# A change to a kernel

A Trainium2 kernel in raw Bass. Each change is traced through the code before it is run; then its result is given, and at the end why.

## The inputs

From the reference program:

~~~python
kernel_name = 'mk_adaln_attn_ffn_d2_seqx_r4_0ed9b6'
~~~

The reference program's inputs, by name, type and shape:

~~~text
x: float32 [4, 512, 512]
fside_BxSxS_0: float32 [4, 512, 512]
cond_512: float32 [4, 128]
L0_cond_w: float32 [512]
L0_cond_u: float32 [512]
L0_attn_Wq: float32 [512, 2048]
L0_attn_Wk: float32 [512, 2048]
L0_attn_Wv: float32 [512, 2048]
L0_attn_Wg: float32 [512, 48]
L0_attn_Wo: float32 [2048, 512]
L0_cond2_w: float32 [512]
L0_cond2_u: float32 [512]
L0_ffn_router_w: float32 [8, 512]
L0_ffn_gate_w: float32 [8, 352, 512]
L0_ffn_up_w: float32 [8, 352, 512]
L0_ffn_down_w: float32 [8, 512, 352]
L1_cond_w: float32 [512]
L1_cond_u: float32 [512]
L1_attn_w_attn: float32 [512, 1536]
L1_attn_b_attn: float32 [1536]
L1_attn_w_proj: float32 [512, 512]
L1_attn_b_proj: float32 [512]
L1_cond2_w: float32 [512]
L1_cond2_u: float32 [512]
L1_ffn_W0: float32 [2048, 512]
L1_ffn_bias0: float32 [2048]
L1_ffn_W1: float32 [512, 2048]
L1_ffn_bias1: float32 [512]
~~~

## The kernel

This version passes the check below. Parts that the changes do not touch are left out, as marked.

~~~python
from contextlib import ExitStack
import numpy as np
import concourse.bass as bass
from concourse import mybir
ALU = mybir.AluOpType
ACT = mybir.ActivationFunctionType
AX = mybir.AxisListType.X
F32 = mybir.dt.float32
F16 = mybir.dt.float16
BF16 = mybir.dt.bfloat16
I32 = mybir.dt.int32
P = 128
B, T, C = 4, 512, 512
CC = C // P
TT = T // P
LAYERS = 4
# ... lines 17 to 26 left out
E, I = 8, 352
KI = (I + P - 1) // P
NT = B * TT
SLOT_TILES = NT + E - 1
F = 2048
NF = F // P
WSCALE = 64.0
class Tally:
    def __init__(self, sem, start=0):
        self.sem, self.n, self.base = sem, start, 0
# ... lines 37 to 45 left out
class Core:
    def __init__(self, nc, ctx, dram):
        self.nc, self.ctx, self.d = nc, ctx, dram
    def sem(self, name):
        return self.nc.alloc_semaphore(name=name)
    def scratch(self, name, shape):
        return self.nc.dram_tensor(name, shape, F32).ap()
def constants(k):
    nc, ctx = k.nc, k.ctx
    k.ident = ctx.enter_context(nc.sbuf_tensor("ident", [P, P], F32))
# ... lines 56 to 61 left out
    with nc.Block() as block:
        @block.gpsimd
        def _(pool):
# ... lines 65 to 71 left out
            pool.affine_select(out=k.causal_b[:], in_=k.causal_b[:], compare_op=ALU.is_ge, fill=NEG,
                               base=0, pattern=[[-1, P]], channel_multiplier=1).then_inc(made, 1)
class Wkv:
    def __init__(self, k, ctx, name, tiles, slots, raws=1):
        nc = k.nc
        self.k, self.tiles, self.raws = k, tiles, raws
        def sb(n, s):
            return ctx.enter_context(nc.sbuf_tensor(f"{name}_{n}", s, F32))
# ... lines 80 to 84 left out
        self.nl = [sb(f"nl{i}", [P, 2, T]) for i in range(slots)]
# ... lines 86 to 105 left out
    def act_log(self, act, u, slot, b, n, stores):
# ... lines 107 to 109 left out
        act.activation(self.nl[slot][:, 1, :], self.bwd[:, 0, :], ACT.Ln,
                       scale=self.constant("omd", b, n)).then_inc(self.s["ln"], 1)
# ... lines 112 to 188 left out
def guarded_log(dve, out, la, lsig):
    return dve.scalar_tensor_tensor(out=out, in0=la, scalar=LOG_GUARD, in1=lsig, op0=ALU.max, op1=ALU.add)
def conditioned(dve, out, num, fomd, inverse):
    return dve.scalar_tensor_tensor(out=out, in0=num, scalar=fomd, in1=inverse, op0=ALU.mult, op1=ALU.mult)
def wkv_setup(k):
    nc, d, ctx = k.nc, k.d, k.ctx
    UNITS = CC * LAYERS
    names = ("decay", "omd", "beyond", "eu", "cap", "fomd")
    k.wkv = {n: ctx.enter_context(nc.sbuf_tensor("wk_" + n, [P, B, UNITS], F32)) for n in names}
    with ExitStack() as tmp:
        def sb(n, s):
            return tmp.enter_context(nc.sbuf_tensor("ws_" + n, s, F32))
# ... lines 201 to 204 left out
        less, inv = sb("less", [P, B, UNITS]), sb("inv", [P, B, UNITS])
        loaded, act_step, step = k.sem("ws_loaded"), k.sem("ws_act_step"), Tally(k.sem("ws_dve_step"))
        with nc.Block() as block:
# ... lines 208 to 223 left out
            def _(dve):
                def then(ins):
                    dve.wait_ge(step.sem, step.inc(ins))
# ... lines 227 to 244 left out
                then(dve.tensor_tensor(w["fomd"][:], w["omd"][:],
                                       factor[:].unsqueeze(2).to_broadcast([P, B, UNITS]), ALU.mult))
def layer0_attn(k):
    nc, d = k.nc, k.d
    G = H0 // CC
    with ExitStack() as ctx:
        def sb(n, s, dt=F32):
            return ctx.enter_context(nc.sbuf_tensor("a0_" + n, s, dt))
# ... lines 253 to 303 left out
        wkv = Wkv(k, ctx, "wkv0", 2, PER)
# ... lines 305 to 351 left out
        with nc.Block() as block:
            @block.sync
            def _(sp):
# ... lines 355 to 380 left out
                def zero_slots(it):
                    rows = (SLOT_TILES + 1) * P // (B * CC)
# ... lines 383 to 434 left out
            def _(pool):
                pool.memset(zeros[:], 0.0).then_inc(s["const"], 1)
                pool.memset(wmask[:], 0.0).then_inc(s["const"], 1)
                pool.memset(cmask[:], 0.0).then_inc(s["const"], 1)
                pool.memset(seen[:], 1.0 / BLK).then_inc(s["const"], 1)
                pool.wait_ge(s["const"], 4)
                pool.affine_select(out=wmask[:], in_=wmask[:], compare_op=ALU.is_ge, fill=NEG, base=0,
                                   pattern=[[1, 3 * BLK]], channel_multiplier=-1).then_inc(s["const"], 1)
                pool.wait_ge(s["const"], 5)
                pool.affine_select(out=wmask[:], in_=wmask[:], compare_op=ALU.is_ge, fill=NEG, base=WIN,
                                   pattern=[[-1, 3 * BLK]], channel_multiplier=1).then_inc(s["const"], 1)
                pool.affine_select(out=cmask[:], in_=cmask[:], compare_op=ALU.is_ge, fill=NEG, base=1 - BLK,
                                   pattern=[[P, TT], [-BLK, NBLK]], channel_multiplier=1).then_inc(s["const"], 1)
                pool.affine_select(out=seen[:], in_=seen[:], compare_op=ALU.is_ge, fill=0.0, base=1 - BLK,
                                   pattern=[[P, TT]], channel_multiplier=1).then_inc(s["const"], 1)
# ... lines 450 to 458 left out
                def rope(g, n):
                    pool.wait_ge(s["swapped"], g * 2 + n + 1)
                    pool.tensor_tensor(rb[:, n, :], rb[:, n, :], rot[:, 2 * n + 1, :],
                                       ALU.mult).then_inc(s["roped"], 1)
                    pool.wait_ge(s["cosed"], g * 2 + n + 1)
                    pool.wait_ge(s["roped"], g * 2 + n + 1)
                    pool.tensor_tensor(qk[:, n, :], ra[:, n, :], rb[:, n, :], ALU.add).then_inc(s["q_sb"], 1)
# ... lines 466 to 506 left out
            def _(act):
                def split(g, i):
                    act.wait_ge(s["wraw"], g * 16 + 16)
                    act.activation(wraw[:], wraw[:], ACT.Copy, scale=WSCALE).then_inc(s["w64"], 1)
                    act.wait_ge(s["w64"], g + 1)
                    act.activation(w16[:, i, 0], wraw[:], ACT.Copy).then_inc(s["whi"], 1)
                def sigmoid(out, x, steps, before, done, scale=-1.0):
                    act.activation(out, x, ACT.Exp, scale=scale).then_inc(steps, 1)
                    act.wait_ge(steps, before + 1)
                    act.activation(out, out, ACT.Ln, bias=1.0).then_inc(steps, 1)
                    act.wait_ge(steps, before + 2)
                    act.activation(out, out, ACT.Exp, scale=-1.0).then_inc(done, 1)
                def y_log(n):
                    act.wait_ge(s["x_loaded"], n * 16 + 16)
                    if not (isinstance(n, int) and n == 0):
                        act.wait_ge(s["yf"], n)
                    act.activation(sg[:], xc[:], ACT.Exp, scale=-1.0).then_inc(s["sig_step"], 1)
                    act.wait_ge(s["sig_step"], n + 1)
                    act.activation(sg[:], sg[:], ACT.Ln, bias=1.0).then_inc(s["sig"], 1)
                def y_invert(n):
                    act.wait_ge(s["lsum"], n + 1)
                    act.activation(sg[:], sg[:], ACT.Exp, scale=-1.0).then_inc(s["inv"], 1)
                def y_high(c, n):
                    act.wait_ge(s["yf"], n + 1)
                    act.activation(ynew(0, c, n), yf[:], ACT.Copy).then_inc(s["yhi"], 1)
# ... lines 532 to 534 left out
                act.activation(wg[:], wg[:], ACT.Copy, scale=WSCALE).then_inc(s["wg64"], 1)
                act.wait_ge(s["wg64"], 1)
                act.activation(wg16[:, 0], wg[:], ACT.Copy).then_inc(s["wg_hi"], 1)
                wkv.act_prepare(act, 0, 0, 1)
                for c in range(CC):
# ... lines 540 to 549 left out
                    act.activation(wo_raw[c % 2][:], wo_raw[c % 2][:], ACT.Copy, scale=WSCALE).then_inc(s["wo64"], 1)
                    act.wait_ge(s["wo64"], c + 1)
                    act.activation(wo_part(0, c), wo_raw[c % 2][:], ACT.Copy).then_inc(s["wo_hi"], 1)
                    if c < CC - 1:
                        y_high(c, c)
                def swap(g, n):
                    act.wait_ge(s["cosed"], g * 2 + n + 1)
                    act.activation(rb[0:64, n, :], psq[n][64:P, :], ACT.Copy)
                    act.activation(rb[64:P, n, :], psq[n][0:64, :], ACT.Copy).then_inc(s["swapped"], 1)
                def exps(g):
                    for bank, tiles in BANK_TILES:
                        act.wait_ge(s["nmax"], g * 3 + bank + 1)
                        for j in tiles:
                            act.activation(cols(ps, j), cols(ps, j), ACT.Exp, bias=nmax[:, 0, j:j + 1],
                                           accum_out=sums[:, 1, j:j + 1]).then_inc(s["expd"], 1)
                            act.activation(wcols(ewn, j), wcols(sw, j), ACT.Exp, bias=nmax[:, 1, j:j + 1],
                                           scale=-1.0, accum_out=sums[:, 2, j:j + 1]).then_inc(s["expd"], 1)
                    act.wait_ge(s["cmp_step"], g * CMP_STEPS + 2)
                    act.activation(ec[:], sc2[:], ACT.Exp).then_inc(s["cmp_e"], 1)
                def turn(g, group, i):
                    for m in range(3):
                        act.wait_ge(s["turned"], g * 3 + m + 1)
                        w = 256 if m == 2 else 512
                        act.activation(tt_[:, m, 0:w], ps[m][:, 0:w], ACT.Copy).then_inc(s["t_sb"], 1)
                    act.wait_ge(s["pv"], g + 1)
                    act.wait_ge(s["o_lo"], g)
                    act.activation(of[:], pso[:], ACT.Copy).then_inc(s["of"], 1)
                    act.wait_ge(s["of"], g + 1)
                    act.activation(o_part(group, 0, i), of[:], ACT.Copy).then_inc(s["o_hi"], 1)
                def group(b, c, first, output_before):
                    u, u1 = group_units(b, c)
                    for i in range(G):
# ... lines 582 to 588 left out
                        act.activation(v[:, i % 2].rearrange("p t n -> p (t n)"), psv[:], ACT.Copy,
                                       scale=1.0 / WSCALE).then_inc(s["v_sb"], 1)
# ... lines 591 to 625 left out
            def _(pe):
# ... lines 627 to 697 left out
                def group(b, c, first, output_before):
                    it = b * CC + c
                    og, oc = (it + 1) % 2, (c + (CC - 1)) % CC
                    for i in range(G):
                        g = b * H0 + c * G + i
                        before = output_before or not first
# ... lines 704 to 713 left out
                        if i == 0 and before:
# ... lines 715 to 726 left out
            def _(dve):
                dve.sem_inc(s["acc"], 1)
                def log_sum(n, u):
                    dve.wait_ge(s["sig"], n + 1)
                    dve.wait_ge(wkv.s["ln"], u + 1)
                    guarded_log(dve, sg[:], wkv.nl[0][:, 1, :], sg[:]).then_inc(s["lsum"], 1)
                def condition(n, b, c):
                    dve.wait_ge(s["inv"], n + 1)
                    if not (isinstance(n, int) and n == 0):
                        dve.wait_ge(s["ylo"], n)
                    conditioned(dve, yf[:], wkv.nl[0][:, 0, :], wkv.constant("fomd", b, c * LAYERS),
                                sg[:]).then_inc(s["yf"], 1)
                wkv.dve_prepare(dve, 0, 0, 0)
                for c in range(CC):
                    wkv.dve_sums(dve, c, 0, c * LAYERS)
                    wkv.join(dve, c, 0, 0)
                    wkv.dve_prepare(dve, c + 1, *((0, (c + 1) * LAYERS) if c + 1 < CC else (1, 0)))
# ... lines 744 to 746 left out
                dve.wait_ge(s["const"], 8)
                dve.wait_ge(s["rot"], 16)
                def gates(b):
# ... lines 750 to 753 left out
                    dve.tensor_tensor(gate[:, :, 0, :], gate[:, :, 0, :],
                                      seen[:].unsqueeze(1).to_broadcast([P, H0, TT]), ALU.mult).then_inc(s["gates"], 1)
                def rope(g, n):
                    dve.wait_ge(s["qproj"], g * 2 + n + 1)
                    dve.wait_ge(s["q_sb"], g * 2)
                    dve.tensor_tensor(ra[:, n, :], psq[n][:], rot[:, 2 * n, :], ALU.mult).then_inc(s["cosed"], 1)
                def sum_keys(g):
                    dve.wait_ge(s["q_sb"], g * 2 + 2)
                    dve.tensor_reduce(ksum[:], qk[:, 1, :].rearrange("p (m n) -> p m n", n=BLK), AX,
                                      ALU.add).then_inc(s["ksum"], 1)
                def softmax(b, g, h, between):
                    c = g * CMP_STEPS
                    for bank, tiles in BANK_TILES:
                        dve.wait_ge(s["scores"], g * 3 + bank + 1)
                        for j in tiles:
                            dve.tensor_reduce(nmax[:, 0, j:j + 1], cols(ps, j), AX, ALU.max, negate=True)
                            i = dve.tensor_tensor_reduce(out=wcols(sw, j), in0=win(ps, j), in1=wcols(wmask, j),
                                                         scale=-1.0, scalar=3.0e38, op0=ALU.add, op1=ALU.min,
# ... lines 772 to 774 left out
                    dve.scalar_tensor_tensor(
                        out=sc[:], in0=pso[:, 0:TT * NBLK].rearrange("p (t m) -> p t m", t=TT),
                        scalar=1.0 / BLK, in1=cmask[:], op0=ALU.mult, op1=ALU.add).then_inc(s["sc"], 1)
# ... lines 778 to 784 left out
                    dve.tensor_reduce(sums[:, 0, :], ec[:], AX, ALU.add).then_inc(s["cmp_step"], 1)
# ... lines 786 to 790 left out
                    dve.tensor_tensor(coef[:], rsum[:], gate[:, bass.ds(h, 1)].rearrange("p a k t -> p (a k) t"),
                                      ALU.mult).then_inc(s["cmp_step"], 1)
                    dve.wait_ge(s["cmp_step"], c + 5)
                    dve.tensor_tensor(pc[:], ec[:], coef[:, 0, :].unsqueeze(2).to_broadcast([P, TT, NBLK]),
                                      ALU.mult).then_inc(s["coef"], 1)
                    dve.wait_ge(s["coef"], g + 1)
                    for n, j in enumerate((3, 2, 1, 0)):
                        dve.scalar_tensor_tensor(
# ... lines 799 to 801 left out
                            op0=ALU.mult, op1=ALU.add).then_inc(s["p_step"], 1)
                    rope(g + 1, 1)
                    for n, j in enumerate((3, 2, 1, 0)):
                        dve.wait_ge(s["p_step"], g * TT + n + 1)
                        dve.scalar_tensor_tensor(out=win(pt, j), in0=wcols(ewn, j), scalar=coef[:, 2, j:j + 1],
                                                 in1=win(pt, j), op0=ALU.mult, op1=ALU.add).then_inc(s["p"], 1)
                def output(group, co, loads):
                    dve.wait_ge(s["out_ps"], group * CC + co + 1)
                    dve.wait_ge(s["acc_loaded"], loads * 16)
                    dve.scalar_tensor_tensor(out=acc[:, co, :], in0=psg[:], scalar=1.0 / WSCALE, in1=acc[:, co, :],
                                             op0=ALU.mult, op1=ALU.add).then_inc(s["acc"], 1)
                def group(b, c, first, output_before):
                    u, u1 = group_units(b, c)
                    bn, it = (b + 1) % B, b * CC + c
                    for i in range(G):
# ... lines 817 to 819 left out
                        if i == 0 and leading(b, first):
                            wkv.dve_forward(dve, u, bn, c * LAYERS)
                        if i == 1 and leading(b, first):
                            for m in range(2):
                                wkv.dve_backward(dve, u, bn, c * LAYERS, m)
                        if i == 2:
                            wkv.dve_forward(dve, u1, b, c * LAYERS + 1)
                        if i == 2 and not final(b):
                            dve.wait_ge(wkv.s["num"], u + 1)
                            condition((b + 1) * CC + c, bn, c)
                        if i == 3:
                            for m in range(2):
                                wkv.dve_backward(dve, u1, b, c * LAYERS + 1, m)
                        def between():
                            if i == 0 and (output_before or not first):
                                output(it - 1, 0, b * CC if first else b * CC + CC)
                            if i == 1:
                                wkv.dve_prepare(dve, u1, *unit_of(b, c, 1))
                            if i == 3 and not final(b):
                                wkv.dve_prepare(dve, u + 2, *unit_of(b, c, PER))
                            rope(g + 1, 0)
                        if i and (output_before or not first):
                            output(it - 1, i, b * CC if first else b * CC + CC)
                        sum_keys(g)
                        softmax(b, g, c * G + i, between)
                        if i == 1 and not final(b):
                            log_sum((b + 1) * CC + c, u)
                rope(0, 0)
                rope(0, 1)
                run(dve, group, lambda: [output(B * CC - 1, co, B * CC) for co in range(CC)])
class ExpertWeights:
    def __init__(self, k, ctx):
        self.gate_up = ctx.enter_context(k.nc.sbuf_tensor("gate_up", [P, E, 2, CC, I], F32))
        self.down = ctx.enter_context(k.nc.sbuf_tensor("down", [P, E, KI, C], F32))
        self.loaded = [k.sem(f"expert_loaded{e}") for e in range(E)]
def moe_and_attention(k):
    with ExitStack() as ctx:
        w = ExpertWeights(k, ctx)
        moe_route(k, w)
        moe_experts(k, w)
    with ExitStack() as ctx:
        w = Layer1Weights(k, ctx)
        moe_combine(k, w)
        layer1_attn(k, w)
def moe_route(k, w):
    nc, d = k.nc, k.d
    with ExitStack() as ctx:
# ... lines 867 to 875 stand in the diff
        first = sb("first", [P, E])
        best = sb("best", [P, NT])
        diff = sb("diff", [P, NT])
# ... lines 879 to 884 stand in the diff
        base = sb("base", [P, E])
# ... lines 886 to 928 stand in the diff
                for i in range(NT):
                    pool.indirect_dma_start(d["slot_x"], bass.IndirectOffsetOnAxis(ap=k.slot[:, i:i + 1], axis=0),
                                            rows[:, i, :], None).then_inc(s["scattered"], 16)
                pool.wait_ge(s["scattered"], 16 * NT)
# ... lines 933 to 994 stand in the diff
                def wide(a, n=E):
                    return a.unsqueeze(2).to_broadcast([P, a.shape[1], n])
                then(m)
                dve.tensor_tensor(diff[:], top[:, :, 1], top[:, :, 0], ALU.subtract).then_inc(s["math"], 1)
# ... lines 999 to 1009 stand in the diff
                dve.wait_ge(s["sums"], 1)
                then(dve.tensor_copy(count[:], pss[:, NT * E:NT * E + E]))
                then(dve.tensor_tensor(over, wide(count[:], NT), steps[:], ALU.is_gt))
                then(dve.tensor_reduce(tiles[:], over, AX, ALU.add))
# ... lines 1014 to 1020 stand in the diff
                dve.tensor_copy(k.slot[:], slotf[:]).then_inc(s["slots"], 1)
                then(dve.tensor_tensor(past, tile_no[:], ends[:].unsqueeze(1).to_broadcast([P, SLOT_TILES, E]),
                                       ALU.is_ge))
                then(dve.tensor_reduce(expertf[:], past, AX, ALU.add))
                then(dve.tensor_scalar(expertf[:], expertf[:], float(E - 1), None, ALU.min))
                then(dve.tensor_copy(k.tile_expert[:], expertf[:]))
def moe_experts(k, w):
    nc, d = k.nc, k.d
    with ExitStack() as ctx:
        def sb(n, s, dt=F32):
            return ctx.enter_context(nc.sbuf_tensor("me_" + n, s, dt))
        xin = sb("xin", [P, 2, C])
        xT = sb("xT", [P, 2, C])
        sg = sb("sg", [P, I])
        gs = sb("gs", [P, I])
        a = sb("a", [P, 2, KI * P])
        aT = sb("aT", [P, KI * P])
        yo = sb("yo", [P, 2, C])
        psx = ctx.enter_context(nc.psum_tensor("pse_x", [P, 512], F32))
        psg = ctx.enter_context(nc.psum_tensor("pse_g", [P, 512], F32))
        psu = ctx.enter_context(nc.psum_tensor("pse_u", [P, 512], F32))
        psa = ctx.enter_context(nc.psum_tensor("pse_a", [P, 512], F32))
        psd = ctx.enter_context(nc.psum_tensor("pse_d", [P, 512], F32))
        s = {n: k.sem("me_" + n) for n in (
            "experts", "x0", "x1", "x_ps", "xT", "gate", "up", "sig_step", "sig", "gated", "a", "a_pad", "a_ps", "aT", "down", "y", "stored0",
            "stored1")}
        last = SLOT_TILES - 1
        LAYER = 2
        UNITS = B * CC
        SCANS = 3
        wkv = Wkv(k, ctx, "wkv2", 2, 2, raws=2)
        def scans(j):
            return range(min((j - 1) * SCANS, UNITS * 4), min(j * SCANS, UNITS * 4))
        def unit(u):
            return u // CC, u % CC * LAYERS + LAYER
        with nc.Block() as block:
            @block.sync
            def _(sp):
                def load(j):
                    if j >= 2:
                        sp.wait_ge(s["x_ps"], j - 1)
                    sp.dma_start(xin[:, j % 2, :], d["slot_x"][j * P:(j + 1) * P, :]).then_inc(s[f"x{j % 2}"], 16)
                def store(j):
                    sp.wait_ge(s["y"], j + 1)
                    sp.dma_start(d["slot_y"][j * P:(j + 1) * P, :], yo[:, j % 2, :]).then_inc(s[f"stored{j % 2}"], 16)
                load(0)
                load(1)
                for j in range(SLOT_TILES):
                    if j + 2 <= SLOT_TILES:
                        load(j + 2)
                    store(j)
                for i in range(2):
                    sp.wait_ge(s[f"stored{i}"], 16 * ((SLOT_TILES + 1 - i) // 2))
            @block.gpsimd
            def _(pool):
                for e in range(E):
# ... lines 1077 to 1085 left out
            def _(pe):
                pe.wait_ge(s["a_pad"], 1)
                def turn_x(j):
# ... lines 1089 to 1092 left out
                    for c in range(CC):
                        mm = pe.transpose(psx[:, c * P:(c + 1) * P], xin[:, i, c * P:(c + 1) * P], k.ident[:])
                    mm.then_inc(s["x_ps"], 1)
                def gate_up(j):
                    e = pe.value_load(k.tile_expert[0:1, j:j + 1], min_val=0, max_val=E - 1)
                    pe.wait_ge(s["experts"], e + 1)
                    pe.wait_ge(s["xT"], j + 1)
                    for n, (ps, done) in enumerate(((psg, "gate"), (psu, "up"))):
                        for c in range(CC):
                            mm = pe.matmul(ps[:, 0:I], xT[:, j % 2, c * P:(c + 1) * P],
                                           w.gate_up[:, bass.ds(e, 1), n, c, :].rearrange("p a n -> p (a n)"),
                                           start=c == 0, stop=c == CC - 1)
                        mm.then_inc(s[done], 1)
                def turn_a(j):
                    pe.wait_ge(s["a"], j + 1)
                    for c in range(KI):
                        mm = pe.transpose(psa[:, c * P:(c + 1) * P], a[:, j % 2, c * P:(c + 1) * P], k.ident[:])
                    mm.then_inc(s["a_ps"], 1)
                def down(j):
                    e = pe.value_load(k.tile_expert[0:1, j:j + 1], min_val=0, max_val=E - 1)
# ... lines 1113 to 1115 left out
                    for c in range(KI):
                        mm = pe.matmul(psd[:], aT[:, c * P:(c + 1) * P],
                                       w.down[:, bass.ds(e, 1), c, :].rearrange("p a n -> p (a n)"),
# ... lines 1119 to 1123 left out
                for j in range(1, SLOT_TILES):
# ... lines 1125 to 1131 left out
            def _(act):
                def take_x(j):
                    act.wait_ge(s["x_ps"], j + 1)
                    act.activation(xT[:, j % 2, :], psx[:], ACT.Copy).then_inc(s["xT"], 1)
                def sigmoid(j):
# ... lines 1137 to 1139 left out
                    act.activation(sg[:], psg[:, 0:I], ACT.Exp, scale=-1.0).then_inc(s["sig_step"], 1)
                    act.wait_ge(s["sig_step"], j * 2 + 1)
                    act.activation(sg[:], sg[:], ACT.Ln, bias=1.0).then_inc(s["sig_step"], 1)
                    act.wait_ge(s["sig_step"], j * 2 + 2)
                    act.activation(sg[:], sg[:], ACT.Exp, scale=-1.0).then_inc(s["sig"], 1)
# ... lines 1145 to 1159 left out
                for j in range(1, SLOT_TILES):
# ... lines 1161 to 1167 left out
            def _(dve):
                dve.memset(a[:], 0.0).then_inc(s["a_pad"], 1)
                dve.wait_ge(s["a_pad"], 1)
                def mul(j):
                    dve.wait_ge(s["sig"], j + 1)
                    dve.tensor_tensor(gs[:], sg[:], psg[:, 0:I], ALU.mult).then_inc(s["gated"], 1)
                    dve.wait_ge(s["gated"], j + 1)
                    dve.wait_ge(s["up"], j + 1)
                    dve.tensor_tensor(a[:, j % 2, 0:I], gs[:], psu[:, 0:I], ALU.mult).then_inc(s["a"], 1)
# ... lines 1177 to 1210 left out
def moe_combine(k, w):
    nc, d = k.nc, k.d
    with ExitStack() as ctx:
        def sb(n, s, dt=F32):
            return ctx.enter_context(nc.sbuf_tensor("mc_" + n, s, dt))
        got = sb("got", [P, NT, C])
        yw = sb("yw", [P, 2, C])
        xt = sb("xt", [P, 2, CC, T])
        ps = [ctx.enter_context(nc.psum_tensor(f"psc_{i}", [P, 512], F32)) for i in range(2)]
        s = {n: k.sem("mc_" + n) for n in ("x0", "x1", "weighted", "turned", "x2", "stored")}
        gathered = [k.sem(f"mc_gathered{b}") for b in range(B)]
        with nc.Block() as block:
# ... lines 1223 to 1233 left out
            def _(sp):
                for b in range(B):
                    if b >= 2:
                        sp.wait_ge(s["stored"], 16 * (b - 1))
                    sp.dma_start(xt[:, b % 2], d["x1"][b].rearrange("c p n -> p c n")).then_inc(s[f"x{b % 2}"], 16)
                    if b >= 1:
                        sp.wait_ge(s["x2"], TT * b)
                        sp.dma_start(d["x2"][b - 1].rearrange("c p n -> p c n"), xt[:, (b - 1) % 2]).then_inc(s["stored"], 16)
                sp.wait_ge(s["x2"], TT * B)
                sp.dma_start(d["x2"][B - 1].rearrange("c p n -> p c n"), xt[:, (B - 1) % 2]).then_inc(s["stored"], 16)
# ... lines 1244 to 1254 left out
            def _(dve):
                def weigh(i):
# ... lines 1257 to 1259 left out
                    dve.tensor_scalar(yw[:, i % 2, :], got[:, i, :], k.weight[:, i:i + 1], None,
                                      ALU.mult).then_inc(s["weighted"], 1)
                weigh(0)
                for i in range(NT):
# ... lines 1264 to 1270 left out
                    dve.tensor_tensor(x, ps[i % 2][:].rearrange("p (c n) -> p c n", c=CC), x, ALU.add).then_inc(s["x2"], 1)
class Layer1Weights:
    def __init__(self, k, ctx):
        def sb(n, s, dt=F32):
            return ctx.enter_context(k.nc.sbuf_tensor("w1_" + n, s, dt))
# ... lines 1276 to 1280 left out
        self.s = {n: k.sem("w1_" + n) for n in ("raw0", "raw1", "w64", "whi", "wlo")}
    def act_split(self, act):
# ... lines 1283 to 1291 left out
        for n in range(CC):
            act.wait_ge(s[f"raw{n % 2}"], (n // 2 + 1 + (n % 2 == 0)) * 16)
            src = self.raw[:, n % 2]
            act.activation(src, src, ACT.Copy, scale=WSCALE).then_inc(s["w64"], 1)
            act.wait_ge(s["w64"], n + 1)
            act.activation(self.w16[:, 0, n], src, ACT.Copy).then_inc(s["whi"], 1)
            load(n + 2)
        act.activation(self.wp[:], self.wp[:], ACT.Copy, scale=WSCALE).then_inc(s["w64"], 1)
        act.wait_ge(s["w64"], CC + 1)
        act.activation(self.wp16[:, 0], self.wp[:], ACT.Copy).then_inc(s["whi"], 1)
# ... lines 1302 to 1309 left out
def layer1_attn(k, w):
    nc, d = k.nc, k.d
    with ExitStack() as ctx:
        def sb(n, s, dt=F32):
            return ctx.enter_context(nc.sbuf_tensor("a1_" + n, s, dt))
# ... lines 1315 to 1345 left out
        s = {n: k.sem("a1_" + n) for n in (
# ... lines 1347 to 1349 left out
        SCALE = float(np.float32(1.0) / np.sqrt(np.float32(D1)))
        PARTS = ((0, 0), (0, 1), (1, 0))
        wkv = Wkv(k, ctx, "wkv3", 1, 1)
# ... lines 1353 to 1362 left out
        with nc.Block() as block:
            @block.sync
            def _(sp):
                def xg(b, c, n):
                    x = d["x2"][bass.ds(b, 1), c].rearrange("a p n -> (a p) n")
                    nl = d["numlog"][2, bass.ds(b, 1), c].rearrange("a p m n -> (a p) m n")
                    if not (isinstance(n, int) and n == CC):
                        sp.wait_ge(s["yf"], n)
                    sp.dma_start(xc[:], x).then_inc(s["x_loaded"], 16)
                    sp.dma_start(nlc[:], nl).then_inc(s["x_loaded"], 16)
# ... lines 1373 to 1403 left out
                sp.dma_start(nl0[:], d["numlog"][2, 0].rearrange("c p m n -> p c m n")).then_inc(s["first_nl"], 16)
# ... lines 1405 to 1416 left out
                sp.wait_ge(s["x_loaded"], 32 * (B * CC + AHEAD + 1 - CC))
# ... lines 1418 to 1453 left out
            def _(act):
                def y_log(n, side):
# ... lines 1456 to 1458 left out
                    else:
                        x = xc[:]
                        act.wait_ge(s["x_loaded"], n * 32 - 32 * (CC - 1))
# ... lines 1462 to 1470 left out
                def take_q(n, q):
                    act.wait_ge(s["qproj"], n + 1)
                    act.activation(qk16[:, 0, 0], psp[:], ACT.Identity, bias=bq[:, q:q + 1], scale=SCALE / WSCALE)
                    act.activation(qkf[:, 0], psp[:], ACT.Identity, bias=bq[:, q:q + 1],
                                   scale=SCALE / WSCALE).then_inc(s["q"], 1)
                def take_k(n, q):
                    act.wait_ge(s["kproj"], n + 1)
                    act.activation(qk16[:, 1, 0], psp[:], ACT.Identity, bias=bqk[:, 1, q:q + 1], scale=1.0 / WSCALE)
                    act.activation(qkf[:, 1], psp[:], ACT.Identity, bias=bqk[:, 1, q:q + 1],
                                   scale=1.0 / WSCALE).then_inc(s["k"], 1)
# ... lines 1481 to 1486 left out
                def exps(h, i):
                    for bank, tiles in BANK_TILES:
                        act.wait_ge(s["nmax"], h * 3 + bank + 1)
                        for j in tiles:
                            act.activation(cols(ef[:, i % 2], j), cols(ps[i % 2], j), ACT.Exp,
                                           bias=nmax[:, i % 2, j:j + 1],
# ... lines 1493 to 1673 left out
            def _(dve):
                def numlog(n):
# ... lines 1676 to 1780 left out
def layer1_ffn(k):
    nc, d = k.nc, k.d
    with ExitStack() as ctx:
        def sb(n, s, dt=F32):
            return ctx.enter_context(nc.sbuf_tensor("f_" + n, s, dt))
# ... lines 1786 to 1793 left out
        xt = sb("xt", [P, 2, CC, T])
        nl = sb("nl", [P, CC, 2, T])
# ... lines 1796 to 1811 left out
        with nc.Block() as block:
# ... lines 1813 to 1848 left out
            def _(act):
# ... lines 1850 to 1865 left out
                def gelu(b, n):
                    act.wait_ge(s["hid"], b * NF + n + 1)
                    act.activation(h[:, n, :], psh[n % 4][:], ACT.Gelu, bias=b0[:, n:n + 1],
                                   scale=1.0 / WSCALE).then_inc(s["gelu"], 1)
                def outputs(b):
                    for co in range(CC):
# ... lines 1872 to 1874 left out
                        act.activation(e16[:, co % 2, :], pse[co % 2][:], ACT.Identity, bias=b1[:, co:co + 1],
                                       scale=1.0 / WSCALE).then_inc(s["e16"], 1)
# ... lines 1877 to 1928 left out
            def _(dve):
# ... lines 1930 to 1934 left out
                def condition(b, first):
# ... lines 1936 to 1940 left out
                    for c in range(CC):
                        dve.wait_ge(s["inv"], b * CC + c + 1)
                        fomd = k.wkv["fomd"][:, b:b + 1, c * LAYERS + 3] if isinstance(b, int) else \
# ... lines 1944 to 1967 left out
def rotation():
    half = D0 // 2
    inv = np.float32(1.0) / np.float32(10000.0) ** (np.arange(half, dtype=np.float32) / np.float32(half))
# ... lines 1971 to 1973 left out
    scale = np.float32(D0 ** -0.5)
# ... lines 1975 to 1977 left out
def layouts(i):
    a = {n: np.asarray(v) for n, v in i.items()}
    def rows(w):
# ... lines 1981 to 2033 left out
~~~

## The check

Each version is built for the chip and then run in the instruction-level simulator with its race detector on. The run must end, and the outputs must be finite and agree with the reference within bounds. A version can fail by a data race, a semaphore race, a deadlock, NaN or inf, wrong values, a read of memory that it has not written, or a refusal by the build. The simulator fills memory that was never written with NaN and refuses most reads of bytes that still belong to an earlier tile.

## Change 1, to the kernel above

~~~diff
--- before.py
+++ after.py
@@ -867,9 +867,8 @@
         def sb(n, s, dt=F32):
             return ctx.enter_context(nc.sbuf_tensor("mr_" + n, s, dt))
         wr = sb("wr", [P, CC, E])
-        xt = sb("xt", [P, CC, T])
+        xt = sb("xt", [P, 2, CC, T])
         nl = sb("nl", [P, CC, 2, T])
-        yt = sb("yt", [P, CC, T])
         rows = sb("rows", [P, NT, C])
         logits = sb("logits", [P, NT, E])
         top = sb("top", [P, NT, 8])
@@ -879,6 +878,7 @@
         ones = sb("ones", [P, P])
         prior = sb("prior", [P, P])
         steps = sb("steps", [P, E, NT])
+        going = sb("going", [P, E, NT])
         tiles = sb("tiles", [P, E])
         count = sb("count", [P, E])
         ends = sb("ends", [P, E])
@@ -886,43 +886,49 @@
         slotf = sb("slotf", [P, NT])
         tile_no = sb("tile_no", [P, SLOT_TILES, E])
         expertf = sb("expertf", [P, SLOT_TILES])
-        spare = xt[:].rearrange("p c n -> p (c n)")
+        spare = xt[:, 0].rearrange("p c n -> p (c n)")
         def after_loads(lo, n, m):
             return spare[:, lo:lo + n * m].rearrange("p (n m) -> p n m", m=m)
-        pick, onehot, place = (after_loads(i * 256, NT, E) for i in range(3))
-        before, past, over = after_loads(768, NT + 1, E), after_loads(1024, SLOT_TILES, E), after_loads(1280, E, NT)
-        psr = ctx.enter_context(nc.psum_tensor("psr_l", [P, 512], F32))
-        pst = [ctx.enter_context(nc.psum_tensor(f"psr_t{i}", [P, 512], F32)) for i in range(2)]
+        pick, place = after_loads(0, NT, E), after_loads(256, NT, E)
+        chosen, upto, over = (after_loads(i * 256, E, NT) for i in range(2, 5))
+        onehot = chosen.rearrange("p e t -> p t e")
+        past = after_loads(1280, SLOT_TILES, E)
+        psr = [ctx.enter_context(nc.psum_tensor(f"psr_l{i}", [P, 512], F32)) for i in range(2)]
+        pst = [ctx.enter_context(nc.psum_tensor(f"psr_t{i}", [P, 512], F32)) for i in range(TT)]
         pss = ctx.enter_context(nc.psum_tensor("psr_s", [P, 512], F32))
         s = {n: k.sem("mr_" + n) for n in (
             "router", "x_loaded", "const", "sig_step", "sig", "lsum", "inv", "y", "logits_ps", "logits", "rows_ps",
             "rows", "math", "sums", "exp", "slots", "scattered")}
+        nl_loaded = [k.sem(f"mr_nl_loaded{c}") for c in range(CC)]
         with nc.Block() as block:
             @block.sync
             def _(sp):
                 sp.dma_start(wr[:], d["router"]).then_inc(s["router"], 16)
                 for b in range(B):
-                    if b:
-                        sp.wait_ge(s["sig"], b * CC)
-                    sp.dma_start(xt[:], d["x1"][b].rearrange("c p n -> p c n")).then_inc(s["x_loaded"], 16)
-                    if b:
-                        sp.wait_ge(s["y"], b * CC)
-                    sp.dma_start(nl[:], d["numlog"][1, b].rearrange("c p m n -> p c m n")).then_inc(s["x_loaded"], 16)
+                    if b >= 2:
+                        sp.wait_ge(s["rows_ps"], (b - 1) * TT)
+                    sp.dma_start(xt[:, b % 2], d["x1"][b].rearrange("c p n -> p c n")).then_inc(s["x_loaded"], 16)
+                    for c in range(CC):
+                        if b:
+                            sp.wait_ge(s["y"], (b - 1) * CC + c + 1)
+                        sp.dma_start(nl[:, c], d["numlog"][1, b, c]).then_inc(nl_loaded[c], 16)
                 for e in range(E):
                     sp.dma_start(w.gate_up[:, e], d["gate_up"][:, e]).then_inc(w.loaded[e], 16)
                     sp.dma_start(w.down[:, e], d["down"][:, e]).then_inc(w.loaded[e], 16)
             @block.gpsimd
             def _(pool):
                 pool.memset(ones[:], 1.0).then_inc(s["const"], 1)
-                pool.memset(prior[:], 1.0).then_inc(s["const"], 1)
+                pool.memset(prior[:], 0.0).then_inc(s["const"], 1)
                 pool.iota(first[:], pattern=[[-1, E]], base=E, channel_multiplier=0,
                           allow_small_or_imprecise_dtypes=True).then_inc(s["const"], 1)
                 pool.iota(steps[:], pattern=[[0, E], [P, NT]], base=0, channel_multiplier=0,
                           allow_small_or_imprecise_dtypes=True).then_inc(s["const"], 1)
                 pool.iota(tile_no[:], pattern=[[1, SLOT_TILES], [0, E]], base=0, channel_multiplier=0,
                           allow_small_or_imprecise_dtypes=True).then_inc(s["const"], 1)
-                pool.wait_ge(s["const"], 5)
-                pool.affine_select(out=prior[:], in_=prior[:], compare_op=ALU.is_gt, fill=0.0, base=0,
+                pool.memset(going[:], 1.0).then_inc(s["const"], 1)
+                pool.wait_ge(s["const"], 6)
+                pool.memset(going[:, :, 0:1], 0.0).then_inc(s["const"], 1)
+                pool.affine_select(out=prior[:], in_=prior[:], compare_op=ALU.is_gt, fill=-1.0, base=0,
                                    pattern=[[1, P]], channel_multiplier=-1).then_inc(s["const"], 1)
                 pool.wait_ge(s["slots"], 1)
                 pool.wait_ge(s["rows"], NT)
@@ -933,62 +939,76 @@
             @block.scalar
             def _(act):
                 act.preload_act_table_set("natural_log_exp_and_others")
-                with act.Fori(0, B) as b:
-                    act.wait_ge(s["x_loaded"], b * 32 + 32)
+                def take_rows(b):
+                    for t in range(TT):
+                        act.wait_ge(s["rows_ps"], b * TT + t + 1)
+                        act.activation(rows[:, b * TT + t, :], pst[t][:], ACT.Copy).then_inc(s["rows"], 1)
+                for b in range(B):
+                    y = xt[:, b % 2]
+                    act.wait_ge(s["x_loaded"], b * 16 + 16)
                     for c in range(CC):
-                        act.activation(yt[:, c, :], xt[:, c, :], ACT.Exp, scale=-1.0).then_inc(s["sig_step"], 1)
+                        act.activation(y[:, c, :], y[:, c, :], ACT.Exp, scale=-1.0).then_inc(s["sig_step"], 1)
                     for c in range(CC):
                         act.wait_ge(s["sig_step"], b * CC + c + 1)
-                        act.activation(yt[:, c, :], yt[:, c, :], ACT.Ln, bias=1.0).then_inc(s["sig"], 1)
+                        act.activation(y[:, c, :], y[:, c, :], ACT.Ln, bias=1.0).then_inc(s["sig"], 1)
                     for c in range(CC):
                         act.wait_ge(s["lsum"], b * CC + c + 1)
-                        act.activation(yt[:, c, :], yt[:, c, :], ACT.Exp, scale=-1.0).then_inc(s["inv"], 1)
-                    for t in range(TT):
-                        act.wait_ge(s["rows_ps"], b * TT + t + 1)
-                        act.activation(rows[:, bass.ds(b * TT + t, 1), :].rearrange("p a n -> p (a n)"),
-                                       pst[t % 2][:], ACT.Copy).then_inc(s["rows"], 1)
+                        act.activation(y[:, c, :], y[:, c, :], ACT.Exp, scale=-1.0).then_inc(s["inv"], 1)
+                    if b:
+                        take_rows(b - 1)
+                take_rows(B - 1)
                 act.wait_ge(s["math"], 1)
                 act.activation(diff[:], diff[:], ACT.Exp).then_inc(s["exp"], 1)
             @block.tensor
             def _(pe):
                 pe.wait_ge(s["router"], 16)
-                with pe.Fori(0, B) as b:
+                for b in range(B):
+                    y = xt[:, b % 2]
                     pe.wait_ge(s["y"], b * CC + CC)
+                    if b >= 2:
+                        pe.wait_ge(s["logits"], b - 1)
                     for t in range(TT):
                         for c in range(CC):
-                            mm = pe.matmul(psr[:, t * E:(t + 1) * E], yt[:, c, t * P:(t + 1) * P], wr[:, c, :],
+                            mm = pe.matmul(psr[b % 2][:, t * E:(t + 1) * E], y[:, c, t * P:(t + 1) * P], wr[:, c, :],
                                            start=c == 0, stop=c == CC - 1)
                     mm.then_inc(s["logits_ps"], 1)
                     for t in range(TT):
-                        if t >= 2:
-                            pe.wait_ge(s["rows"], b * TT + t - 1)
+                        if b:
+                            pe.wait_ge(s["rows"], (b - 1) * TT + t + 1)
                         for c in range(CC):
-                            mm = pe.transpose(pst[t % 2][:, c * P:(c + 1) * P], yt[:, c, t * P:(t + 1) * P], k.ident[:])
+                            mm = pe.transpose(pst[t][:, c * P:(c + 1) * P], y[:, c, t * P:(t + 1) * P], k.ident[:])
                         mm.then_inc(s["rows_ps"], 1)
                 pe.wait_ge(s["math"], 2)
-                pe.wait_ge(s["const"], 6)
-                pe.matmul(pss[:, 0:NT * E], prior[:], onehot.rearrange("p t e -> p (t e)"), start=True, stop=False)
-                pe.matmul(pss[:, 0:NT * E], ones[:], before[:, 0:NT, :].rearrange("p t e -> p (t e)"),
+                pe.wait_ge(s["const"], 8)
+                pe.matmul(pss[:, 0:NT * E], prior[:], chosen.rearrange("p e t -> p (e t)"), start=True, stop=False)
+                pe.matmul(pss[:, 0:NT * E], ones[:], upto.rearrange("p e t -> p (e t)"),
                           start=False, stop=True)
-                pe.matmul(pss[:, NT * E:NT * E + E], ones[:], before[:, NT, :], start=True,
+                pe.matmul(pss[:, NT * E:NT * E + E], ones[:], upto[:, :, NT - 1], start=True,
                           stop=True).then_inc(s["sums"], 1)
             @block.vector
             def _(dve):
-                with dve.Fori(0, B) as b:
+                def take_logits(b):
+                    dve.wait_ge(s["logits_ps"], b + 1)
+                    dve.tensor_copy(logits[:, b * TT:(b + 1) * TT, :],
+                                    psr[b % 2][:, 0:TT * E].rearrange("p (t e) -> p t e", t=TT)).then_inc(s["logits"], 1)
+                    dve.wait_ge(s["logits"], b + 1)
+                    for i in range(b * TT, (b + 1) * TT):
+                        m = dve.max(top[:, i, :], logits[:, i, :])
+                    return m
+                for b in range(B):
+                    y = xt[:, b % 2]
                     for c in range(CC):
                         dve.wait_ge(s["sig"], b * CC + c + 1)
-                        guarded_log(dve, yt[:, c, :], nl[:, c, 1, :], yt[:, c, :]).then_inc(s["lsum"], 1)
+                        dve.wait_ge(nl_loaded[c], b * 16 + 16)
+                        guarded_log(dve, y[:, c, :], nl[:, c, 1, :], y[:, c, :]).then_inc(s["lsum"], 1)
                     for c in range(CC):
                         dve.wait_ge(s["inv"], b * CC + c + 1)
-                        fomd = k.wkv["fomd"][:, bass.ds(b, 1), c * LAYERS + 1]
-                        conditioned(dve, yt[:, c, :], nl[:, c, 0, :], fomd, yt[:, c, :]).then_inc(s["y"], 1)
-                    dve.wait_ge(s["logits_ps"], b + 1)
-                    dve.tensor_copy(logits[:, bass.ds(b * TT, TT), :],
-                                    psr[:, 0:TT * E].rearrange("p (t e) -> p t e", t=TT)).then_inc(s["logits"], 1)
-                dve.wait_ge(s["const"], 6)
-                dve.wait_ge(s["logits"], B)
-                for i in range(NT):
-                    m = dve.max(top[:, i, :], logits[:, i, :])
+                        conditioned(dve, y[:, c, :], nl[:, c, 0, :], k.wkv["fomd"][:, b:b + 1, c * LAYERS + 1],
+                                    y[:, c, :]).then_inc(s["y"], 1)
+                    if b:
+                        take_logits(b - 1)
+                m = take_logits(B - 1)
+                dve.wait_ge(s["const"], 8)
                 step = Tally(k.sem("mr_step"))
                 def then(ins):
                     dve.wait_ge(step.sem, step.inc(ins))
@@ -999,11 +1019,10 @@
                 then(dve.tensor_tensor(pick, logits[:], wide(top[:, :, 0]), ALU.is_equal))
                 then(dve.tensor_tensor(pick, pick, first[:].unsqueeze(1).to_broadcast([P, NT, E]), ALU.mult))
                 then(dve.tensor_reduce(best[:], pick, AX, ALU.max))
-                then(dve.memset(before[:, 0, :], 0.0))
                 then(dve.tensor_tensor(onehot, wide(best[:]), first[:].unsqueeze(1).to_broadcast([P, NT, E]),
                                        ALU.is_equal))
-                for i in range(NT):
-                    then(dve.tensor_tensor(before[:, i + 1, :], before[:, i, :], onehot[:, i, :], ALU.add))
+                then(dve.tensor_tensor_scan(upto.rearrange("p e t -> p (e t)"), going[:].rearrange("p e t -> p (e t)"),
+                                            chosen.rearrange("p e t -> p (e t)"), 0.0, ALU.mult, ALU.add))
                 dve.wait_ge(s["exp"], 1)
                 then(dve.tensor_scalar(diff[:], diff[:], 1.0, None, ALU.add))
                 dve.reciprocal(k.weight[:], diff[:]).then_inc(s["math"], 1)
@@ -1014,7 +1033,7 @@
                 then(dve.tensor_tensor_scan(ends[:], ones[:, 0:E], tiles[:], 0.0, ALU.mult, ALU.add))
                 then(dve.tensor_tensor(base[:], ends[:], tiles[:], ALU.subtract))
                 then(dve.tensor_scalar(base[:], base[:], float(P), None, ALU.mult))
-                then(dve.tensor_tensor(place, pss[:, 0:NT * E].rearrange("p (t e) -> p t e", t=NT),
+                then(dve.tensor_tensor(place, pss[:, 0:NT * E].rearrange("p (e t) -> p t e", t=NT),
                                        base[:].unsqueeze(1).to_broadcast([P, NT, E]), ALU.add))
                 then(dve.tensor_tensor(place, place, onehot, ALU.mult))
                 then(dve.tensor_reduce(slotf[:], place, AX, ALU.add))
~~~

### Trace

1. The hunks in order.
 - Tiles: `xt` becomes `[P, 2, CC, T]`, `yt` goes, and `going` `[P, E, NT]` is added.
 - Views: `spare` is now `xt[:, 0]`. `chosen`, `upto` and `over` are `[E, NT]`; `onehot` is a permuted view of `chosen`; `before` is gone.
 - PSUM: `psr` has 2 banks, `pst` 4, `pss` 1. New semaphores `nl_loaded[c]`.
 - sync: loads go to `xt[:, b % 2]`, with one `nl` load per c; `x_loaded` now counts the x loads only.
 - gpsimd: `prior` is 0/-1, `going` is built, and `const` reaches 8.
 - scalar: the b loop is unrolled and works in place; `take_rows` runs one b late.
 - tensor: two logit banks, four row banks, new final matmuls.
 - vector: `take_logits` runs one b late, waits `nl_loaded`, and a scan replaces the 16 adds.
 - `place` reads `pss` as "(e t)".

2. Space and views. Removing `yt` and doubling `xt` balance; `going` adds 8·16·4 = 512 bytes per partition. The views start at 0, 256, 512, 768, 1024 and 1280. Five are 128 wide and `past` is 23·8 = 184, ending at 1464 of 2048, so nothing overlaps. PSUM takes 2+4+1 = 7 banks of 2 KiB, within 8 for these allocations.

3. Can the vector engine write `pick` into `xt[:, 0]` while b=2 data there is still read? `pick` follows `take_logits(3)`, which waits `logits_ps` >= 4. That increment is on a b=3 matmul, issued after all b=2 matmuls and transposes. The Trainium skill's TensorE page says matmuls complete in program order, so the b=2 reads are over.

4. The `nl` loads. For b=0 there are four DMAs, one semaphore each, no wait. For b=1, c=0 the queue waits `y` >= 1, the conditioned op that reads `nl[:, 0, 0]`; the read of `nl[:, 0, 1]` precedes it through `lsum` and `inv`. The vector engine waited `nl_loaded[0]` >= 16 before that read. So the load that takes it to 32 cannot start until the first has counted fully. At b=3 the wait is `y` >= 8+c+1, again of b=2. One load in flight per semaphore: this is sound.

5. The x loads. Sync issues, at b=0, `sp.dma_start(xt[:, b % 2], ...).then_inc(s["x_loaded"], 16)`, then four `nl` loads without a wait. At b=1 the guard is `if b >= 2:`, which is false, so the load of `xt[:, 1]` with the same `x_loaded` goes out at once. Scalar at b=0 runs `act.wait_ge(s["x_loaded"], b * 16 + 16)`, that is >= 16. Can that be met by the wrong increments? Both loads are outstanding and together may supply 32. The DMA page says each participating engine posts its own +1, the engines finish independently, and two in-flight DMAs on one semaphore let a wait pass before the earlier one has landed. For example 12 from load 0 and 4 from load 1 give 16.

6. Does anything else order load 0 before load 1? Between the two issues there are only the b=0 `nl` loads, on other semaphores, and no wait. The shared queue does not help: the same page says completion is not FIFO per issuing engine. Scalar has no other wait before `act.activation(y[:, c, :], y[:, c, :], ACT.Exp, scale=-1.0)`. Nothing closes it.

7. The later trips. Load 2 waits `rows_ps` >= 4, which follows only b=0 work on the tensor engine; it does not show load 1 landed. So the wait for 32 at b=1 can also be filled by load 2. Load 3 waits `rows_ps` >= 8, which needs b=1 read, yet load 2 may be pending, so the wait for 48 has the same shape. The last wait, 64, needs all increments and is exact. In the version before, each trip's wait was b·32+32, the total of both loads issued up to then, and the next x load waited `sig` >= b·CC, so no later increment could fill it.

8. Progress. Tensor b=1 needs `y` 8, then at its transposes `rows` 1, from `take_rows(0)`, which scalar runs after the b=1 `inv` ops. Those need `lsum` from vector, which needs `nl_loaded` at 32 after `y` 1..4. Tensor b=2 waits `logits` >= 1 from `take_logits(0)`, issued after b=1's `y`. Sync at b=3 waits `rows_ps` 8, which comes from tensor b=1. No cycle appears.

9. PSUM sharing. `pst[t]` is rewritten only after `rows` >= (b-1)·4+t+1; `psr[0]` is rewritten at b=2 after `logits` >= 1, and `psr[1]` at b=3 after `logits` >= 2. Each engine pair on a bank is ordered.

10. Routing arithmetic. `prior[p, j]` keeps 0 where j-p > 0, else -1, so its product is minus the chosen tokens at p >= j. `upto` is an inclusive scan per expert, since `going` is 0 at t=0 of each e. Ones times `upto` minus that gives the tokens before j in tile t plus all earlier tiles: the exclusive place. Count uses `upto[:, :, NT - 1]`. `const` is six increments, then two, matching 8.

11. Ranking. The only fault found is the x load semaphore: two unordered DMAs raise `x_loaded` while a wait for 16 stands. The reused semaphore is met at the first wait of the scalar queue, on every schedule where issue proceeds. A semaphore race is forecast ahead of any data consequence of reading `xt[:, 0]` early.

Verdict before the run: it fails with a semaphore race (chance of passing: 7 in 100).

### Result

The version failed with a semaphore race.

~~~text
SemaphoreRace: Activation (I-10417) waits for semaphore $113 mr_x_loaded >= 16, which can be met by SP (I-10299) (incremented it to 16) and also by SP (I-10304) (incremented it to 32): on hardware the wait may pass after either.
~~~

## Trying a fix

Steps 5 to 7 found this fault: I-10299 and I-10304 are the unordered loads of xt[:, 0] and xt[:, 1], both able to satisfy mr_x_loaded >= 16. The repair uses one semaphore per half of xt, which keeps the early load; an added sync wait would serialize it.

~~~diff
--- before.py
+++ after.py
@@ -898,5 +898,5 @@
         pss = ctx.enter_context(nc.psum_tensor("psr_s", [P, 512], F32))
         s = {n: k.sem("mr_" + n) for n in (
-            "router", "x_loaded", "const", "sig_step", "sig", "lsum", "inv", "y", "logits_ps", "logits", "rows_ps",
+            "router", "x0", "x1", "const", "sig_step", "sig", "lsum", "inv", "y", "logits_ps", "logits", "rows_ps",
             "rows", "math", "sums", "exp", "slots", "scattered")}
         nl_loaded = [k.sem(f"mr_nl_loaded{c}") for c in range(CC)]
@@ -908,5 +908,5 @@
                     if b >= 2:
                         sp.wait_ge(s["rows_ps"], (b - 1) * TT)
-                    sp.dma_start(xt[:, b % 2], d["x1"][b].rearrange("c p n -> p c n")).then_inc(s["x_loaded"], 16)
+                    sp.dma_start(xt[:, b % 2], d["x1"][b].rearrange("c p n -> p c n")).then_inc(s[f"x{b % 2}"], 16)
                     for c in range(CC):
                         if b:
@@ -946,5 +946,5 @@
                 for b in range(B):
                     y = xt[:, b % 2]
-                    act.wait_ge(s["x_loaded"], b * 16 + 16)
+                    act.wait_ge(s[f"x{b % 2}"], (b // 2 + 1) * 16)
                     for c in range(CC):
                         act.activation(y[:, c, :], y[:, c, :], ACT.Exp, scale=-1.0).then_inc(s["sig_step"], 1)
~~~

Each semaphore now serves loads b and b + 2 with waits for 16 and 32. Load b + 2 waits for rows_ps of trip b, which follows y, inv and sig_step, hence scalar's wait on load b. No uncounted increment can satisfy that wait. One more semaphore is allocated. The remaining risk is a hidden fault in the late take_rows and take_logits or in the scan; the printed orders and counts agree, so a pass is likely. Chance of passing: 89 in 100.

The patched version passed the check.

The run confirms that the split into `x0` and `x1` passes the check, though the patched version was not run on a chip. It cures the fault: each slot's next load is ordered after scalar's wait for its last one. No added wait holds back the b=1 load, so the overlap stays, at the price of one more semaphore. The three hunks were tested together only.

## Why change 1 failed

The deciding rule is in the Trainium skill's DMA page: the engines of one DMA finish independently, so partial counts of a later DMA can fill a wait meant for an earlier one. Before the change each wait was for `b * 32 + 32`, the total issued so far, and the next x load waited for `sig` at `b * CC`, after scalar had passed that wait. A chip could be harmed: `ACT.Exp` may read parts of `xt[:, 0]` that have not landed.

The trace in hindsight. Steps 5 and 6 decided the case and hold: the false guard at b=1 leaves both loads open on one semaphore, and nothing else orders them. Step 7's account of the earlier kernel and of the waits for 32 and 48 recounts correctly; the message names only the wait for 16, and the patch removes all three. The patched version keeps the `nl` loads, the views, the bank order and the scan of steps 2 to 4 and 8 to 10, so its pass agrees with those steps without settling the chip.

To carry over. When a load is double-buffered and the wait before its second issue is dropped, check whether both loads raise one semaphore while a wait for the first still stands; one cure is a semaphore for each slot, with a slot's next load ordered after the wait for its last, or after the increments that this wait counts.
